# A change to a kernel

A Trainium2 kernel in Tile for eight cores. Each change is traced through the code before it is run; then its result is given, and at the end why.

## The inputs

From the reference program:

~~~python
kernel_name = 'mk_seq_preln_d1_jaxref_r8_daf3a8'
~~~

The reference program's inputs, by name, type and shape, before any split over the cores:

~~~text
L0_attn_x: bfloat16 [1, 2048, 256]
L0_attn_global_tokens: bfloat16 [1, 16, 256]
L0_attn_ln_scale: bfloat16 [256]
L0_attn_ln_bias: bfloat16 [256]
L0_attn_Wq: bfloat16 [256, 256]
L0_attn_Wk: bfloat16 [256, 256]
L0_attn_Wv: bfloat16 [256, 256]
L0_attn_Wo: bfloat16 [256, 256]
L0_ffn_gate_w: bfloat16 [64, 256]
L0_ffn_w_gate: bfloat16 [64, 176, 256]
L0_ffn_w_up: bfloat16 [64, 176, 256]
L0_ffn_w_down: bfloat16 [64, 256, 176]
L0_ffn_sh_gate: bfloat16 [352, 256]
L0_ffn_sh_up: bfloat16 [352, 256]
L0_ffn_sh_down: bfloat16 [256, 352]
~~~

## The kernel

This version passes the check below. Parts that the changes do not touch are left out, as marked.

~~~python
import contextlib
import numpy as np
import ml_dtypes
import concourse.bass as bass
from concourse import mybir
from concourse.kernels.custom_comms.mesh import (
    tile_mesh_allgather_device,
    tile_mesh_alltoall_device,
)
BF = mybir.dt.bfloat16
F32 = mybir.dt.float32
ALU = mybir.AluOpType
ACT = mybir.ActivationFunctionType
AX = mybir.AxisListType
GROUPS = [list(range(8))]
D = 256
NEG = -30000.0
CAP = 32
# ... lines 19 to 25 stand in the diff
    p = np.arange(128)
    ident = np.eye(128, dtype=np.float32)
    upper = (p[:, None] <= p[None, :]).astype(np.float32)
    slot = np.broadcast_to(np.repeat(np.arange(CAP) + 1.0, 8)[None, :], (128, CAP * 8))
# ... lines 30 to 33 left out
    first = mask.copy()
    first[:64, :32] = NEG
    shared = np.concatenate([ident, mask, upper, slot], 1).astype(ml_dtypes.bfloat16)
    before = np.stack([np.broadcast_to((np.arange(8) < c)[None, :], (128, 8)) for c in range(8)])
    percore = np.concatenate([np.stack([first] + [mask] * 7), before], 2).reshape(8 * 128, 120).astype(ml_dtypes.bfloat16)
    return shared, percore
def kernel(tc, ins, outs):
# ... lines 41 to 46 left out
    with contextlib.ExitStack() as st:
        sb = st.enter_context(tc.sbuf_pool(name="sb", bufs=1))
        wk = st.enter_context(tc.sbuf_pool(name="wk", bufs=2))
        pp = st.enter_context(tc.psum_pool(name="pp", bufs=1))
        def mm_tile(name):
            return pp.tile([128, 512], F32, name=name, tag="mm", bufs=7)
# ... lines 53 to 55 left out
        def evac(out_ap, in_ap, eng=None):
            if eng is None:
                flip[0] ^= 1
                eng = "v" if flip[0] else "s"
            if eng == "v":
                nc.vector.tensor_copy(out_ap, in_ap)
            else:
                nc.scalar.copy(out_ap, in_ap)
        xo = sb.tile([128, 2, D], BF, name="xo")
        xh = sb.tile([32, D], BF, name="xh")
        xg = sb.tile([128, D], BF, name="xg")
        pcore = sb.tile([128, 120], BF, name="pcore")
# ... lines 68 to 76 stand in the diff
        nc.gpsimd.dma_start(out=xg[0:16], in_=ins["L0_attn_global_tokens"][0, :, :])
        lnp = sb.tile([128, 2, 2], BF, name="lnp")
        nc.gpsimd.dma_start(out=lnp[:, 0, :], in_=ins["L0_attn_ln_scale"][:].rearrange("(c p) -> p c", p=128))
        nc.gpsimd.dma_start(out=lnp[:, 1, :], in_=ins["L0_attn_ln_bias"][:].rearrange("(c p) -> p c", p=128))
        mask0 = pcore[:, 0:112]
        before = pcore[:, 112:120]
        ident = consts[:, 0:128]
        mask1 = consts[:, 128:240]
        upper = consts[:, 240:368]
        slots = consts[:, 368:624]
        def load_T(name, ap, cols=2):
            t = sb.tile([128, cols, ap.shape[0]], BF, name=name)
# ... lines 89 to 99 left out
        wdA = wdA_[:, 0, :].rearrange("p (e d) -> p e d", e=8)
        wdC = wdC_[:, 0, :].rearrange("p (e d) -> p e d", e=8)
# ... lines 102 to 110 left out
        pid_v = nc.vector.partition_id()
# ... lines 112 to 119 left out
        wkT = sb.tile([128, 2, 16, 32], BF, name="wkT")
        nc.vector.memset(wkT[:], 0.0)
        nc.vector.memset(wqT[:], 0.0)
# ... lines 123 to 130 stand in the diff
        nc.gpsimd.memset(xnh[:], 0.0)
        nc.gpsimd.tensor_copy(lns[:], lnp[:])
# ... lines 133 to 141 stand in the diff
        nc.gpsimd.tensor_copy(identf[:], ident)
        def moments(mv_ap, src, n, tag):
            bs = wk.tile([128, 6], F32, name="bs", tag="bs" + tag)
            nc.vector.bn_stats(out=bs[:n], in_=src)
            nc.vector.bn_aggr(out=mv_ap, in_=bs[:n])
        def rstd(out_ap, var_ap, n, tag, double=False):
            l = wk.tile([128, 3], F32, name="lnv", tag="lnv" + tag)
            w = var_ap.shape[1]
            b = epst[:n, 1:2] if double else epst[:n, 0:1]
            nc.scalar.activation(l[:n, 0:w], var_ap, ACT.Ln, bias=b, scale=1.0 + EPS if double else 1.0)
            nc.scalar.activation(out_ap, l[:n, 0:w], ACT.Exp, scale=-0.5)
        xn = sb.tile([128, 2, D], BF, name="xn")
# ... lines 154 to 168 left out
        def globals_in():
            pst = mm_tile("glob")
# ... lines 171 to 175 left out
        def x_transposes(t):
            for k in range(2):
                pst = tr_tile(f"xtr{t}") if k == 0 else mm_tile(f"xtr{t}")
# ... lines 179 to 181 left out
                if t == 0:
                    nc.tensor.transpose(pb[:, 0:32], xnh[:, ks], ident[:, 0:32])
                else:
                    nc.tensor.transpose(pb[:, 0:32], xn[:, 0, ks], ident[:, 96:128])
                src = bass.AP(pb.tensor, pb.offset, [list(pb.ap[0]), [64, 2], [1, 96]])
                dst = xnb[:, k, 2 * t : 2 * t + 2, 0:96]
                if k == 0:
                    nc.vector.tensor_scalar(out=dst, in0=src, scalar1=lns[:, 0, k : k + 1], scalar2=lns[:, 1, k : k + 1], op0=ALU.mult, op1=ALU.add)
                else:
                    nc.scalar.activation(dst, src, ACT.Identity, bias=lns[:, 1, k : k + 1], scale=lns[:, 0, k : k + 1])
        def make_minus():
            cols = ident.rearrange("p (g e) -> p g e", g=4)[:, :, 16:17].rearrange("p g e -> p (g e)")
            nc.vector.tensor_reduce(out=minus[:], in_=cols, axis=AX.X, op=ALU.add, negate=True)
        kT = [sb.tile([128, 4, 224], BF, name=f"kT{t}") for t in range(2)]
# ... lines 196 to 202 stand in the diff
        reps = [None, None]
        msks = [None, None]
        q1 = [sb.tile([128, 4, 128], BF, name=f"q1_{t}") for t in range(2)]
        q2 = [sb.tile([128, 4, 128], BF, name=f"q2_{t}") for t in range(2)]
        S = [{}, {}]
        masks = [mask0, mask1]
        identb = ident.rearrange("p (b q) -> p b q", b=2).unsqueeze(2).to_broadcast([128, 2, 4, 64])
        def warm(n, cols=512):
            w = mm_tile("warm")
            for i in range(n):
                nc.tensor.matmul(w[:, 0:cols], ones[:, 0:128], ones[:, 0:cols], start=True, stop=True)
        def k_proj(t):
            for cp in range(2):
                ps = mm_tile("kps")
                for c in (2 * cp, 2 * cp + 1):
                    for k in range(2):
                        nc.tensor.matmul(
# ... lines 220 to 224 left out
                            skip_group_check=True,
                        )
                dst = kT[t][:, 2 * cp : 2 * cp + 2, :].rearrange("p c n -> p (c n)")
                if cp:
# ... lines 229 to 235 stand in the diff
                    nc.tensor.matmul(
                        qps[:, c * 128 : (c + 1) * 128],
                        wqT[:, k, 4 * c : 4 * c + 4, :].rearrange("p h e -> p (h e)"),
                        xnb[:, k, 2 * t : 2 * t + 2, 32:96],
                        start=(c == 0 and k == 0),
# ... lines 241 to 247 stand in the diff
            for g in gs:
                S[t]["s1"].append(mm_tile(f"s1_{g}"))
                nc.tensor.matmul(
                    S[t]["s1"][g][:, 0:448], ident, masks[t].unsqueeze(1).to_broadcast([128, 4, 112]), start=True, stop=False, skip_group_check=True
                )
        def s1_scores(t, cs):
            s1 = S[t]["s1"]
            for c in cs:
                for b in range(2):
                    for g in range(4):
                        nc.tensor.matmul(
                            s1[g][64 * b : 64 * b + 64, c * 112 : (c + 1) * 112],
                            q1[t][32 * g : 32 * g + 32, c, 64 * b : 64 * b + 64],
                            kT[t][32 * g : 32 * g + 32, c, b * 112 : (b + 1) * 112],
                            start=False,
                            stop=(c == 3),
                            tile_position=(32 * g, 64 * b),
                            skip_group_check=True,
                        )
        def s1_max(t, gs=(0, 1, 2, 3)):
            for g in gs:
                nc.vector.tensor_reduce(
                    out=mxp[t][:, :, g, 16], in_=S[t]["s1"][g][:, 0:448].rearrange("p (c n) -> p c n", c=4), axis=AX.X, op=ALU.max
                )
# ... lines 272 to 303 left out
        def exps(t, gs=(0, 1, 2, 3)):
            s2 = S[t]["s2"]
            S[t].setdefault("pT", [])
            for g in gs:
                p_ = wk.tile([112, 512], BF, name="pT", tag=f"pT{g}")
                nc.scalar.activation(p_[:], s2[g][0:112, :], ACT.Exp)
                S[t]["pT"].append(p_)
# ... lines 311 to 318 left out
        def pv(t):
            ops = mm_tile("ops")
            o3 = ops[:, 0:272].rearrange("p (h e) -> p h e", h=16)
            for g in range(4):
                for c in range(4):
                    for b in range(2):
                        h = 4 * c + g
                        nc.tensor.matmul(
                            o3[64 * b : 64 * b + 64, h, :],
                            S[t]["pT"][g][:, (b * 4 + c) * 64 : (b * 4 + c) * 64 + 64],
# ... lines 329 to 331 left out
                            tile_position=(0, 64 * b),
                            skip_group_check=True,
                        )
            S[t]["o3"] = o3
        def pv_norm(t):
            o3 = S[t]["o3"]
            rec = wk.tile([128, 16], F32, name="rec", tag="rec")
            nc.vector.reciprocal(rec[:], o3[:, :, 16])
# ... lines 340 to 346 stand in the diff
            for k in range(2):
                nc.tensor.transpose(pst[:, k * 128 : (k + 1) * 128], onf[:, k * 128 : (k + 1) * 128], ident)
            oT = wk.tile([128, 2, 128], BF, name="oT", tag="oT")
            nc.vector.tensor_copy(oT[:], pst[:, 0:256].rearrange("p (k n) -> p k n", k=2))
            S[t]["oT"] = oT
        def o_proj(t):
            yps = mm_tile("yps")
            for k in range(2):
                nc.tensor.matmul(yps[:, 0:256], S[t]["oT"][:, k, :], woT[:, k, :], start=(k == 0), stop=(k == 1))
            nc.vector.tensor_tensor(out=x1[t][:], in0=xr[t][:], in1=yps[:, 0:256], op=ALU.add)
            moments(mvr[t][:], x1[t][:], 128, f"r{t}")
# ... lines 358 to 363 left out
        def router_prep():
            gs = wk.tile([64, 1], F32, name="gs", tag="gs")
            nc.vector.tensor_reduce(out=gs[:], in_=gw_raw[:], axis=AX.X, op=ALU.add)
            gm = wk.tile([64, 1], F32, name="gm", tag="gm")
            nc.vector.tensor_scalar(out=gm[:], in0=gs[:], scalar1=1.0 / D, scalar2=None, op0=ALU.mult)
            gwc = wk.tile([64, D], F32, name="gwc", tag="gwc")
            nc.vector.tensor_scalar(out=gwc[:], in0=gw_raw[:], scalar1=gm[:], scalar2=None, op0=ALU.subtract)
            ps = mm_tile("gwt")
            for k in range(2):
                nc.tensor.transpose(ps[:, k * 64 : k * 64 + 64], gwc[:, k * 128 : (k + 1) * 128], identf[0:64, 0:64])
            nc.vector.tensor_copy(gwT[:], ps[:, 0:128].rearrange("p (k d) -> p k d", k=2))
        def r_transpose(t):
            ps = mm_tile("x1t")
            for k in range(2):
                nc.tensor.transpose(ps[:, k * 128 : (k + 1) * 128], x1[t][:, k * 128 : (k + 1) * 128], identf[:])
# ... lines 379 to 429 stand in the diff
        shT = [sb.tile([128, 2, 352], BF, name=f"shT{z}") for z in range(2)]
        sgT, suT = shT
        sdT = sb.tile([128, 3, D], BF, name="sdT")
        def shared_w(z):
            pst = mm_tile("shw")
            pb = pst[:].bitcast(BF)
            for k in range(2):
                for m, (f0, n) in enumerate(sh):
                    nc.tensor.transpose(pb[:, k * 352 + f0 : k * 352 + f0 + n], sh_raw[0:n, z, m, k * 128 : (k + 1) * 128], ident[0:n, 0:n])
            evac(shT[z][:].rearrange("p k f -> p (k f)"), pb[:, 0:704], "v" if z else "s")
        def shared_wd():
            pst = mm_tile("shd")
            pb = pst[:].bitcast(BF)
            for m, (f0, n) in enumerate(sh):
                for r in range(2):
# ... lines 445 to 452 stand in the diff
                    for k in range(2):
                        nc.tensor.matmul(
                            ps[0:n, z * 256 : (z + 1) * 256],
                            w[:, k, f0 : f0 + n],
                            hT[:, k].rearrange("p t n -> p (t n)"),
                            start=(z == 0 and k == 0),
                            stop=(k == 1),
                            skip_group_check=True,
                        )
                s_ = wk.tile([128, 256], BF, name="shs", tag="shs")
                nc.scalar.activation(s_[0:n], ps[0:n, 0:256], ACT.Silu)
                nc.vector.tensor_tensor(out=ash[0:n, m, :], in0=s_[0:n], in1=ps[0:n, 256:512], op=ALU.mult)
        sd_chunks = [sdT[:, 0, :], sdT[:, 1, :], sdT[0:96, 2, :]]
        owT = [sb.tile([128, 16, 128], BF, name=f"owT{t}") for t in range(2)]
        sel = [sb.tile([128, 8, 64], BF, name=f"sel{t}") for t in range(2)]
        slots4 = slots.rearrange("p (s i) -> p s i", s=CAP).unsqueeze(1)
# ... lines 469 to 480 stand in the diff
            nc.vector.tensor_reduce(out=flag[:], in_=ps[0:1, 0:64], axis=AX.X, op=ALU.max)
            return flag
        def rare_load(flag):
            _, (rv,) = nc.values_load_multi_w_load_instructions(flag[:], min_val=0, max_val=4096)
            return rv
        def rare_fix(rv):
# ... lines 487 to 499 stand in the diff
                            nc.tensor.matmul(
                                bps[:, z * 64 : z * 64 + 64],
                                before[:, o : o + 1].to_broadcast([128, 128]),
                                sel[t][:, o, :],
                                start=(z == 0 and t == 0 and o == 0),
                                stop=(z == 0 and t == 1 and o == 7),
                                skip_group_check=True,
                            )
# ... lines 508 to 514 stand in the diff
                    inn = wk.tile([128, 64], F32, name="inn", tag="inn")
                    nc.vector.tensor_scalar(out=inn[:], in0=posm, scalar1=LIM, scalar2=None, op0=ALU.is_le)
                    nc.vector.tensor_tensor(out=gp[:], in0=gp[:], in1=inn[:], op=ALU.subtract)
                    nc.vector.tensor_tensor(out=wov[:, t, :], in0=gp[:], in1=wf[t][:], op=ALU.mult)
                with tc.For_i(0, 64, 1) as e:
                    fr = [sb.tile([128, 2, D], BF, name=f"fr{z}") for z in range(2)]
                    fT = [sb.tile([128, 2, 176], BF, name=f"fT{z}") for z in range(2)]
                    for z, n_ in enumerate(("L0_ffn_w_gate", "L0_ffn_w_up")):
                        wr = ins[n_][:, :, :].rearrange("e f d -> (e f) d")
                        nc.sync.dma_start(out=fr[z][:, 0, :], in_=wr[bass.ds(e * 176, 128), :])
                        nc.sync.dma_start(out=fr[z][0:48, 1, :], in_=wr[bass.ds(e * 176 + 128, 48), :])
                        pst = mm_tile("fw")
# ... lines 527 to 535 left out
                    pst = mm_tile("fw")
# ... lines 537 to 543 left out
                    for m, n in ((0, 128), (1, 48)):
                        ps = mm_tile("fgu")
                        for z in range(2):
                            for k in range(2):
                                nc.tensor.matmul(
# ... lines 549 to 553 left out
                                    skip_group_check=True,
# ... lines 555 to 557 left out
                        nc.vector.tensor_tensor(out=fa[0:n, m, :], in0=fs[0:n], in1=ps[0:n, 256:512], op=ALU.mult)
                    wcol = sb.tile([128, 2], F32, name="wcol")
                    nc.vector.tensor_copy(wcol[:].unsqueeze(2), wov[:, :, bass.ds(e, 1)])
                    for t in range(2):
                        ps = mm_tile("fy")
                        for m, n in ((0, 128), (1, 48)):
                            nc.tensor.matmul(ps[:, 0:256], fa[0:n, m, t * 128 : (t + 1) * 128], fdT[0:n, m, :], start=(m == 0), stop=(m == 1))
                        nc.vector.scalar_tensor_tensor(out=x1[t][:], in0=ps[:, 0:256], scalar=wcol[:, t : t + 1], in1=x1[t][:], op0=ALU.mult, op1=ALU.add)
        ohm = [sb.tile([128, 8, CAP, 8], BF, name=f"ohm{t}") for t in range(2)]
# ... lines 567 to 578 stand in the diff
                pst = tr_tile("owt")
                for i in range(8):
                    c, qd = 4 * c2 + i // 2, i % 2
                    for e4 in range(4):
                        nc.tensor.transpose(pst[32 * e4 : 32 * e4 + 32, i * 128 : (i + 1) * 128], ow[:, c, :, 4 * qd + e4], ident, tile_position=(0, 32 * e4))
                evac(owT[t][:, 8 * c2 : 8 * c2 + 8].rearrange("p q n -> p (q n)"), pst[:], "s")
        oh = [sb.tile([128, 8, CAP, 8], BF, name=f"oh{t}") for t in range(2)]
        xT = [sb.tile([128, 2, 8, 8 * CAP], BF, name=f"xT{t}") for t in range(2)]
        aA = [sb.tile([128, 8, 256], BF, name=f"aA{t}") for t in range(2)]
        aC = [sb.tile([128, 8, 128], BF, name=f"aC{t}") for t in range(2)]
        recv = {}
# ... lines 590 to 596 stand in the diff
                ps = mm_tile("dps")
# ... lines 598 to 604 stand in the diff
                        skip_group_check=True,
                    )
                evac(
                    xT[t][:, :, :, o * CAP : (o + 1) * CAP].rearrange("p j i s -> p j s i"),
                    ps[:].rearrange("p (j s i) -> p j s i", j=2, s=CAP),
                    eng[o],
                )
        def gate_up(t, ep):
            gA, uA, cgu = mm_tile("gA"), mm_tile("uA"), mm_tile("cgu")
            for dst, w in ((gA, wgT), (uA, wuT)):
                for e2 in range(2):
                    e = 2 * ep + e2
                    for k in range(2):
                        nc.tensor.matmul(
# ... lines 619 to 623 left out
                            skip_group_check=True,
                        )
            for z, w in enumerate((wgT, wuT)):
                for e2 in range(2):
                    e = 2 * ep + e2
                    for k in range(2):
                        for hf in range(2):
                            nc.tensor.matmul(
# ... lines 632 to 636 left out
                                tile_position=(0, 64 * hf),
# ... lines 638 to 645 left out
        def down_mm(t, qd):
            eo = wk.tile([128, 8, D], BF, name="eo", tag="eo")
            banks = {o0: mm_tile("dn") for o0 in (0, 4, 2, 6)}
            for o0, bank in banks.items():
                for oo in range(2):
                    for i in range(4):
                        e = 4 * qd + i
                        nc.tensor.matmul(
                            bank[32 * i : 32 * i + 32, oo * 256 : (oo + 1) * 256],
                            aA[t][0:112, e, (o0 + oo) * CAP : (o0 + oo + 1) * CAP],
                            wdA[0:112, e, :],
                            start=(oo == 0),
                            stop=False,
                            tile_position=(0, 32 * i),
                            skip_group_check=True,
                        )
            for o0 in (0, 2):
                for oo in range(2):
                    for i in range(4):
                        for bank, po in ((banks[o0], 0), (banks[o0 + 4], 64)):
                            e = 4 * qd + i
                            nc.tensor.matmul(
                                bank[32 * i : 32 * i + 32, oo * 256 : (oo + 1) * 256],
                                aC[t][po : po + 64, e, (o0 + oo) * CAP : (o0 + oo + 1) * CAP],
                                wdC[po : po + 64, e, :],
                                start=False,
                                stop=True,
                                tile_position=(po, 32 * i),
                                skip_group_check=True,
                            )
            return eo, banks
        def down_out(t, qd, eb):
            eo, banks = eb
            for o0, eng in ((0, "v"), (4, "s"), (2, "v"), (6, "s")):
                evac(eo[:, o0 : o0 + 2].rearrange("p o d -> p (o d)"), banks[o0][:], eng)
        def down_send(t, qd, eb, cc):
            eo = eb[0]
# ... lines 683 to 693 stand in the diff
            for m in range(3):
                nc.tensor.matmul(fps[:, 0:256], ash[0 : sh[m][1], m, t * 128 : (t + 1) * 128], sd_chunks[m], start=(m == 0), stop=False)
        def final_b(t, qd):
                fps = S[t]["fps"]
                for r in range(8):
                    nc.tensor.matmul(fps[:, 0:256], owT[t][:, 2 * r + qd, :], recv[t, qd][:, r, :], start=False, stop=(qd == 1 and r == 7))
        def final_c(t):
            fps = S[t]["fps"]
            fo = sb.tile([128, D], BF, name=f"fo{t}")
            nc.vector.tensor_tensor(out=fo[:], in0=x1[t][:], in1=fps[:, 0:256], op=ALU.add)
# ... lines 704 to 709 stand in the diff
            warm(8)
            x_norms()
            globals_in()
            s1_mask(0, [0, 1, 2, 3])
            make_minus()
            nc.scalar.copy(wkT[:, :, :, 0:16], cmp_(wkc))
            x_rstd_b()
            x_transposes(0)
            nc.vector.tensor_scalar(out=wqT[:, :, :, 0:16], in0=cmp_(wqc), scalar1=0.25, scalar2=None, op0=ALU.mult)
            x_norm_b()
            warm(2)
            k_proj(0)
            q_proj(0)
            x_transposes(1)
            s1_scores(0, [0, 1, 2, 3])
            s1_max(0)
# ... lines 726 to 729 left out
            s2_mask(0, [3])
            warm(2, 256)
# ... lines 732 to 772 stand in the diff
            gate_up(0, 0)
            o_transpose(1)
            gate_up(0, 1)
# ... lines 776 to 814 stand in the diff
            final_c(0)
            with exchange(1) as cc:
# ... lines 817 to 830 stand in the diff
~~~

## The check

Each version is built for the chip and then run in the instruction-level simulator with its race detector on. The run must end, and the outputs must be finite and agree with the reference within bounds. A version can fail by a data race, a semaphore race, a deadlock, NaN or inf, wrong values, a read of memory that it has not written, or a refusal by the build. The simulator fills memory that was never written with NaN and refuses most reads of bytes that still belong to an earlier tile. Tile gives a tile its slot at its first write; tiles of one tag take their slots in the order in which the code first writes them, while other ready work may be reordered; a deadlock over slots is found when the kernel is built.

## Change 1, to the kernel above

~~~diff
--- before.py
+++ after.py
@@ -19,7 +19,8 @@
 EXPERT_CAP = 384.0
 LIM = float(CAP)
 EPS = 1e-5
-PAY = 322
+POS = 66
+LOW = -(2.0**100)
 def input_shard_spec():
     return {}
 def _constants():
@@ -68,9 +69,9 @@
         consts = sb.tile([128, 624], BF, name="consts")
         pid = nc.sync.partition_id()
         nc.sync.dma_start(out=xo[:], in_=x[0, bass.ds(pid * 256, 256), :].rearrange("(t p) d -> p t d", p=128))
+        nc.sync.dma_start(out=xh[:], in_=x[0, bass.ds((pid * 256 + 2016) % 2048, 32), :])
         nc.scalar.dma_start(out=consts[:, 0:240], in_=cs_dram[:, 0:240])
         pid_a = nc.scalar.partition_id()
-        nc.scalar.dma_start(out=xh[:], in_=x[0, bass.ds((pid_a * 256 + 2016) % 2048, 32), :])
         nc.scalar.dma_start(out=pcore[:], in_=cp_dram[bass.ds(pid_a * 128, 128), :])
         nc.scalar.preload_act_table_set("natural_log_exp_and_others")
         nc.gpsimd.memset(xg[:], 0.0)
@@ -123,8 +124,10 @@
         minus = sb.tile([128, 1], F32, name="minus")
         mxp = [sb.tile([128, 4, 4, 32], BF, name=f"mxp{t}") for t in range(2)]
         v_aug = [sb.tile([112, 2, 16, 17], BF, name=f"vaug{t}") for t in range(2)]
-        send = [sb.tile([128, PAY], BF, name=f"send{t}") for t in range(2)]
-        lg = [sb.tile([128, 72], F32, name=f"lg{t}") for t in range(2)]
+        send_h = [sb.tile([128, D], BF, name=f"sendh{t}") for t in range(2)]
+        send_p = [sb.tile([128, POS], BF, name=f"sendp{t}") for t in range(2)]
+        lg = [sb.tile([128, 64], F32, name=f"lg{t}") for t in range(2)]
+        low = sb.tile([128, 72], BF, name="low")
         m8 = [sb.tile([128, 10], F32, name=f"m8{t}") for t in range(2)]
         lns = sb.tile([128, 2, 2], F32, name="lns")
         xnh = sb.tile([128, D], BF, name="xnh")
@@ -133,9 +136,10 @@
         for t in range(2):
             nc.gpsimd.memset(mxp[t][:], 0.0)
             nc.gpsimd.memset(v_aug[t][:, :, :, 16:17], 1.0)
-            nc.gpsimd.memset(lg[t][:, 64:72], -1e30)
-            nc.gpsimd.memset(m8[t][:, 0:2], -1e30)
-            nc.gpsimd.memset(send[t][:, 320:322], 0.0)
+            nc.gpsimd.memset(m8[t][:, 0:2], LOW)
+            nc.gpsimd.memset(send_p[t][:, 64:66], 0.0)
+        nc.gpsimd.memset(low[:, 0:64], 0.0)
+        nc.gpsimd.memset(low[:, 64:72], LOW)
         nhalf = sb.tile([128, 1], F32, name="nhalf")
         nc.gpsimd.memset(nhalf[:], -0.5)
         identf = sb.tile([128, 128], F32, name="identf")
@@ -196,7 +200,8 @@
         x1 = [sb.tile([128, D], F32, name=f"x1_{t}") for t in range(2)]
         xr = [sb.tile([128, D], F32, name=f"xr{t}") for t in range(2)]
         hT = sb.tile([128, 2, 2, 128], BF, name="hT")
-        every = [sb.tile([128, 8, PAY], BF, name=f"every{t}") for t in range(2)]
+        every_h = [sb.tile([128, 8, D], BF, name=f"everyh{t}") for t in range(2)]
+        every_p = [sb.tile([128, 8, POS], BF, name=f"everyp{t}") for t in range(2)]
         mvr = [sb.tile([128, 2], F32, name=f"mvr{t}") for t in range(2)]
         rsr = [sb.tile([128, 1], F32, name=f"rsr{t}") for t in range(2)]
         gwT = sb.tile([128, 2, 64], F32, name="gwT")
@@ -229,7 +234,7 @@
                     nc.scalar.activation(dst, ps[:, 0:448], ACT.Identity, bias=minus[:], scale=1.0)
                 else:
                     nc.vector.tensor_scalar(out=dst, in0=ps[:, 0:448], scalar1=minus[:], scalar2=None, op0=ALU.add)
-        def q_proj(t):
+        def q_proj(t, eng="s"):
             qps = mm_tile("qps")
             for c in range(4):
                 for k in range(2):
@@ -241,7 +246,7 @@
                         stop=False,
                         skip_group_check=True,
                     )
-            nc.scalar.copy(q1[t][:], qps[:].rearrange("p (c n) -> p c n", c=4))
+            evac(q1[t][:], qps[:].rearrange("p (c n) -> p c n", c=4), eng)
             S[t]["qps"] = qps
         def s1_mask(t, gs):
             S[t].setdefault("s1", [])
@@ -340,7 +345,7 @@
             on = wk.tile([128, 16, 16], BF, name="on", tag="on")
             nc.vector.tensor_tensor(out=on[:], in0=o3[:, :, 0:16], in1=rec[:].unsqueeze(2).to_broadcast([128, 16, 16]), op=ALU.mult)
             S[t]["on"] = on
-            nc.gpsimd.tensor_copy(every[t][:, 0, 0:1], rec[:, 0:1])
+            nc.gpsimd.tensor_copy(every_h[t][:, 0, 0:1], rec[:, 0:1])
         def o_transpose(t):
             onf = S[t]["on"][:].rearrange("p h e -> p (h e)")
             pst = tr_tile("otr")
@@ -379,51 +384,68 @@
             x1T = wk.tile([128, 2, 128], F32, name="x1T", tag="x1T")
             nc.scalar.copy(x1T[:], ps[:, 0:256].rearrange("p (k n) -> p k n", k=2))
             S[t]["x1T"] = x1T
+        def r_h(t, cc):
+            nc.vector.tensor_scalar(out=send_h[t][:], in0=x1[t][:], scalar1=mvr[t][:, 0:1], scalar2=rsr[t][:], op0=ALU.subtract, op1=ALU.mult)
+            S[t]["inc"] = cc.remote_dma_broadcast_einops(every_h[t][:], send_h[t][:], remote_sem=cc.sems[0], repeat="R p f -> S p R f")
+        def r_low(t):
+            lps = mm_tile("lps")
+            nc.tensor.matmul(lps[:, 0:72], ident, low[:], start=True, stop=False, skip_group_check=True)
+            S[t]["lps"] = lps
         def r_logits(t):
-            lps = mm_tile("lps")
+            lps = S[t]["lps"]
             for k in range(2):
-                nc.tensor.matmul(lps[:, 0:64], S[t]["x1T"][:, k, :], gwT[:, k, :], start=(k == 0), stop=(k == 1))
-            nc.vector.tensor_copy(lg[t][:, 0:64], lps[:, 0:64])
-            nc.vector.max(out=m8[t][:, 2:10], in_=lg[t][:, 0:64])
+                nc.tensor.matmul(lps[:, 0:64], S[t]["x1T"][:, k, :], gwT[:, k, :], start=False, stop=(k == 1), skip_group_check=True)
+            nc.vector.max(out=m8[t][:, 2:10], in_=lps[:, 0:64])
             rep = sb.tile([128, 72], F32, name=f"rep{t}")
-            nc.vector.match_replace(out=rep[:], in_to_replace=m8[t][:, 0:8], in_values=lg[t][:], imm_value=-3e30)
+            nc.vector.match_replace(out=rep[:], in_to_replace=m8[t][:, 0:8], in_values=lps[:, 0:72], imm_value=-3e30)
             msk = sb.tile([128, 64], BF, name=f"msk{t}")
             nc.vector.tensor_scalar(out=msk[:], in0=rep[:, 0:64], scalar1=-2e30, scalar2=None, op0=ALU.is_lt)
+            nc.vector.tensor_copy(lg[t][:], lps[:, 0:64])
             reps[t] = rep
             msks[t] = msk
-        def r_positions(t):
+        def r_positions(t, cc):
             cps = mm_tile("cps")
             nc.tensor.matmul(cps[:, 0:64], upper, msks[t][:], start=True, stop=True, skip_group_check=True)
             nc.tensor.matmul(cps[0:64, 64:65], msks[t][:], ones[:, 0:1], start=False, stop=True, skip_group_check=True)
-            nc.vector.tensor_scalar(out=send[t][:, 0:256], in0=x1[t][:], scalar1=mvr[t][:, 0:1], scalar2=rsr[t][:], op0=ALU.subtract, op1=ALU.mult)
-            nc.vector.tensor_tensor(out=send[t][:, 256:320], in0=cps[:, 0:64], in1=msks[t][:], op=ALU.mult)
-            nc.vector.tensor_copy(send[t][0:64, 320:321], cps[0:64, 64:65])
-            tile_mesh_allgather_device(tc, every[t][:], send[t][:], "R p f -> S p R f", replica_groups=GROUPS)
+            nc.vector.tensor_tensor(out=send_p[t][:, 0:64], in0=cps[:, 0:64], in1=msks[t][:], op=ALU.mult)
+            nc.vector.tensor_copy(send_p[t][0:64, 64:65], cps[0:64, 64:65])
+            inc = cc.remote_dma_broadcast_einops(every_p[t][:], send_p[t][:], remote_sem=cc.sems[1], repeat="R p f -> S p R f")
+            cc.wait_inc(cc.sems[0], S[t]["inc"], acquire=[every_h[t][:]])
+            cc.wait_inc(cc.sems[1], inc, acquire=[every_p[t][:]])
+        def gather(t):
+            return tc.collective(replica_groups=GROUPS, shared_outs=[every_h[t][:], every_p[t][:]], sems=2)
         wts = [None, None]
         def weights(t):
             ex = wk.tile([128, 64], F32, name="ex", tag="ex")
             zz = wk.tile([128, 2], F32, name="zz", tag="zz")
             nm = wk.tile([128, 2], F32, name="nm", tag="nm")
-            nc.vector.tensor_scalar(out=nm[:, 0:1], in0=rsr[t][:], scalar1=0.5, scalar2=None, op0=ALU.mult)
-            nc.vector.tensor_scalar(out=nm[:, 1:2], in0=m8[t][:, 2:3], scalar1=rsr[t][:], scalar2=-0.5, op0=ALU.mult, op1=ALU.mult)
+            nc.gpsimd.tensor_scalar(out=nm[:, 0:1], in0=rsr[t][:], scalar1=0.5, scalar2=None, op0=ALU.mult)
+            nc.gpsimd.tensor_scalar(out=nm[:, 1:2], in0=m8[t][:, 2:3], scalar1=rsr[t][:], scalar2=-0.5, op0=ALU.mult, op1=ALU.mult)
             th = wk.tile([128, 64], F32, name="th", tag="th")
             dn = wk.tile([128, 64], F32, name="dn", tag="dn")
-            nc.scalar.activation(th[:], lg[t][:, 0:64], ACT.Tanh, bias=nm[:, 1:2], scale=nm[:, 0:1])
+            nc.scalar.activation(th[:], lg[t][:], ACT.Tanh, bias=nm[:, 1:2], scale=nm[:, 0:1])
+            yield
             nc.vector.tensor_scalar(out=dn[:], in0=th[:], scalar1=-1.0, scalar2=1.0, op0=ALU.mult, op1=ALU.add)
+            yield
             nc.vector.reciprocal(dn[:], dn[:])
+            yield
             nc.vector.scalar_tensor_tensor(out=ex[:], in0=th[:], scalar=1.0, in1=dn[:], op0=ALU.add, op1=ALU.mult, accum_out=zz[:, 0:1])
+            yield
             em = wk.tile([128, 64], F32, name="em", tag="em")
             nc.vector.scalar_tensor_tensor(out=em[:], in0=reps[t][:, 0:64], scalar=-2e30, in1=ex[:], op0=ALU.is_lt, op1=ALU.mult, accum_out=zz[:, 1:2])
+            yield
             den = wk.tile([128, 1], F32, name="den", tag="den")
             nc.vector.scalar_tensor_tensor(out=den[:], in0=zz[:, 0:1], scalar=1e-20, in1=zz[:, 1:2], op0=ALU.mult, op1=ALU.add)
+            yield
             nc.vector.reciprocal(den[:], den[:])
-            w = wk.tile([128, 64], F32, name=f"w{t}", tag=f"w{t}")
+            yield
+            w = wk.tile([128, 64], BF, name=f"w{t}", tag=f"w{t}")
             nc.vector.tensor_scalar(out=w[:], in0=em[:], scalar1=den[:], scalar2=None, op0=ALU.mult)
             wts[t] = w
         def h_transpose(t):
             pst = tr_tile("htr")
             for k in range(2):
-                nc.tensor.transpose(pst[:, k * 128 : (k + 1) * 128], send[t][:, k * 128 : (k + 1) * 128], ident)
+                nc.tensor.transpose(pst[:, k * 128 : (k + 1) * 128], send_h[t][:, k * 128 : (k + 1) * 128], ident)
             nc.vector.tensor_copy(hT[:, :, t, :], pst[:, 0:256].rearrange("p (k n) -> p k n", k=2))
         ash = sb.tile([128, 3, 256], BF, name="ash")
         sh = [(0, 128), (128, 128), (256, 96)]
@@ -445,8 +467,9 @@
                     nc.tensor.transpose(pb[0:n, m * 256 + r * 128 : m * 256 + (r + 1) * 128], sd_raw[:, r, f0 : f0 + n], ident)
             evac(sdT[:, 0:2].rearrange("p m d -> p (m d)"), pb[:, 0:512], "s")
             evac(sdT[0:96, 2, :], pb[0:96, 512:768], "s")
-        def shared_expert(ms):
+        def shared_expert(ms, steps=()):
             for m in ms:
+                next(steps, None)
                 f0, n = sh[m]
                 ps = mm_tile("shgu")
                 for z, w in enumerate((sgT, suT)):
@@ -469,12 +492,12 @@
         def own_flag():
             thr = sb.tile([64, 1], BF, name="thr")
             mx = wk.tile([64, 1], F32, name="ownmax", tag="ownmax")
-            nc.vector.tensor_tensor(out=mx[:], in0=send[0][0:64, 320:321], in1=send[1][0:64, 320:321], op=ALU.max)
+            nc.vector.tensor_tensor(out=mx[:], in0=send_p[0][0:64, 64:65], in1=send_p[1][0:64, 64:65], op=ALU.max)
             nc.vector.tensor_scalar(out=thr[:], in0=mx[:], scalar1=LIM, scalar2=1000.0, op0=ALU.is_gt, op1=ALU.mult)
             return thr
         def rare_flag(thr):
             ps = mm_tile("flag")
-            cols = [thr[:]] + [every[t][0:64, o, 320:321] for t in range(2) for o in range(8)]
+            cols = [thr[:]] + [every_p[t][0:64, o, 64:65] for t in range(2) for o in range(8)]
             for i, c in enumerate(cols):
                 nc.tensor.matmul(ps[0:1, 0:64], c, ident[0:64, 0:64], start=(i == 0), stop=(i == len(cols) - 1))
             flag = sb.tile([1, 1], mybir.dt.int32, name="flag")
@@ -487,13 +510,14 @@
             saved = list(wts)
             with tc.If(rv > int(EXPERT_CAP), preferred_fallthrough_block=False):
                 for t in range(2):
-                    weights(t)
+                    for _ in weights(t):
+                        pass
                     h_transpose(t)
                 wf = list(wts)
                 wts[:] = saved
                 bps = mm_tile("base")
                 for t in range(2):
-                    nc.vector.tensor_scalar(out=sel[t][:], in0=every[t][:, :, 256:320], scalar1=0.5, scalar2=None, op0=ALU.is_gt)
+                    nc.vector.tensor_scalar(out=sel[t][:], in0=every_p[t][:, :, 0:64], scalar1=0.5, scalar2=None, op0=ALU.is_gt)
                 for z in range(2):
                     for t in range(2):
                         for o in range(8):
@@ -508,7 +532,7 @@
                 nc.tensor.matmul(bps[:, 64:128], ones[:, 0:128], msks[0][:], start=False, stop=True, skip_group_check=True)
                 wov = sb.tile([128, 2, 64], F32, name="wov")
                 for t in range(2):
-                    posm = send[t][:, 256:320]
+                    posm = send_p[t][:, 0:64]
                     gp = wk.tile([128, 64], F32, name="gp", tag="gp")
                     nc.vector.tensor_tensor(out=gp[:], in0=bps[:, t * 64 : t * 64 + 64], in1=posm, op=ALU.add)
                     nc.vector.tensor_scalar(out=gp[:], in0=gp[:], scalar1=EXPERT_CAP, scalar2=None, op0=ALU.is_le)
@@ -567,12 +591,10 @@
         v4 = lambda a: a.rearrange("p (c i) -> p c i", c=8).unsqueeze(2)
         def own_onehot(t):
             shp = [128, 8, CAP, 8]
-            nc.vector.tensor_tensor(out=ohm[t][:], in0=v4(send[t][:, 256:320]).to_broadcast(shp), in1=slots4.to_broadcast(shp), op=ALU.is_equal)
+            nc.vector.tensor_tensor(out=ohm[t][:], in0=v4(send_p[t][:, 0:64]).to_broadcast(shp), in1=slots4.to_broadcast(shp), op=ALU.is_equal)
         def combine_weights(t):
-            wv = sb.tile([128, 64], BF, name=f"wv{t}")
-            nc.vector.tensor_copy(wv[:], wts[t][:])
             shp = [128, 8, CAP, 8]
-            nc.vector.tensor_tensor(out=ohm[t][:], in0=ohm[t][:], in1=v4(wv[:]).to_broadcast(shp), op=ALU.mult)
+            nc.vector.tensor_tensor(out=ohm[t][:], in0=ohm[t][:], in1=v4(wts[t][:]).to_broadcast(shp), op=ALU.mult)
         def combine_transposes(t, c2s):
             ow = ohm[t]
             for c2 in c2s:
@@ -590,7 +612,7 @@
         def onehot(t, os_=(0, 2, 4, 6)):
             for o in os_:
                 shp = [128, 2, CAP, 8]
-                pm = every[t][:, o : o + 2, bass.ds(pid_v * 8 + 256, 8)].unsqueeze(2)
+                pm = every_p[t][:, o : o + 2, bass.ds(pid_v * 8, 8)].unsqueeze(2)
                 nc.vector.tensor_tensor(out=oh[t][:, o : o + 2], in0=pm.to_broadcast(shp), in1=slots4.to_broadcast(shp), op=ALU.is_equal)
         def dispatch(t, os_, eng):
             for o in os_:
@@ -598,7 +620,7 @@
                 for j in range(2):
                     nc.tensor.matmul(
                         ps[:, j * 256 : (j + 1) * 256],
-                        every[t][:, o, j * 128 : (j + 1) * 128],
+                        every_h[t][:, o, j * 128 : (j + 1) * 128],
                         oh[t][:, o].rearrange("p s i -> p (s i)"),
                         start=(j == 0),
                         stop=(j == 1),
@@ -683,11 +705,51 @@
             rc, sem = recv[t, qd], cc.sems[qd]
             inc = cc.remote_dma_broadcast_einops(rc[:], eo[:], remote_sem=sem, rearrange="R p S f -> S p R f")
             cc.wait_inc(sem, inc, acquire=[rc[:]])
+        def down_half(t, qd, h):
+            if h == 0:
+                S[t]["eo"] = wk.tile([128, 2, 8, 128], BF, name="eo", tag="eo")
+            cols = slice(h * 128, (h + 1) * 128)
+            banks = [mm_tile("dn") for _ in range(2)]
+            for b, bank in enumerate(banks):
+                for oo in range(4):
+                    for i in range(4):
+                        e = 4 * qd + i
+                        nc.tensor.matmul(
+                            bank[32 * i : 32 * i + 32, oo * 128 : (oo + 1) * 128],
+                            aA[t][0:112, e, (4 * b + oo) * CAP : (4 * b + oo + 1) * CAP],
+                            wdA[0:112, e, cols],
+                            start=(oo == 0),
+                            stop=False,
+                            tile_position=(0, 32 * i),
+                            skip_group_check=True,
+                        )
+            for oo in range(4):
+                for i in range(4):
+                    for b, bank in enumerate(banks):
+                        e = 4 * qd + i
+                        nc.tensor.matmul(
+                            bank[32 * i : 32 * i + 32, oo * 128 : (oo + 1) * 128],
+                            aC[t][64 * b : 64 * b + 64, e, oo * CAP : (oo + 1) * CAP],
+                            wdC[64 * b : 64 * b + 64, e, cols],
+                            start=False,
+                            stop=True,
+                            tile_position=(64 * b, 32 * i),
+                            skip_group_check=True,
+                        )
+            for b, eng in ((0, "v"), (1, "s")):
+                evac(S[t]["eo"][:, h, 4 * b : 4 * b + 4].rearrange("p o d -> p (o d)"), banks[b][:], eng)
+        def half_send(t, h, cc):
+            return cc.remote_dma_broadcast_einops(recv[t, 1][:, h], S[t]["eo"][:, h], remote_sem=cc.sems[1 + h], rearrange="R p S f -> S p R f")
+        def half_wait(t, h, inc, cc):
+            cc.wait_inc(cc.sems[1 + h], inc, acquire=[recv[t, 1][:, h]])
         for t in range(2):
             for qd in range(2):
-                recv[t, qd] = sb.tile([128, 8, D], BF, name=f"rc{t}{qd}")
+                recv[t, qd] = sb.tile([128, 2, 8, 128] if t and qd else [128, 8, D], BF, name=f"rc{t}{qd}")
+        fall_h = sb.tile([128, 2, 8, 128], BF, name="fallh")
         def exchange(t):
-            return tc.collective(replica_groups=GROUPS, shared_outs=[recv[t, 0][:], recv[t, 1][:]], sems=2)
+            if t == 0:
+                return tc.collective(replica_groups=GROUPS, shared_outs=[recv[t, 0][:], recv[t, 1][:]], sems=2)
+            return tc.collective(replica_groups=GROUPS, shared_outs=[recv[t, 0][:], recv[t, 1][:], fall_h[:]], sems=5)
         def final_a(t):
             fps = mm_tile("fps")
             S[t]["fps"] = fps
@@ -704,6 +766,33 @@
             fall = sb.tile([128, 8, D], BF, name=f"fall{t}")
             tile_mesh_allgather_device(tc, fall[:], fo[:], "R p f -> S p R f", replica_groups=GROUPS)
             nc.sync.dma_start(out=out[0, :, :].rearrange("(o t p) d -> t p o d", t=2, p=128)[t], in_=fall[:])
+        def last_a(t):
+            S[t]["fph"] = [mm_tile(f"fps{h}") for h in range(2)]
+            for h in range(2):
+                for m in range(3):
+                    nc.tensor.matmul(
+                        S[t]["fph"][h][:, 0:128], ash[0 : sh[m][1], m, t * 128 : (t + 1) * 128], sd_chunks[m][:, h * 128 : (h + 1) * 128], start=(m == 0), stop=False
+                    )
+        def last_b(t):
+            for h in range(2):
+                for r in range(8):
+                    nc.tensor.matmul(S[t]["fph"][h][:, 0:128], owT[t][:, 2 * r, :], recv[t, 0][:, r, h * 128 : (h + 1) * 128], start=False, stop=False)
+        def last_c(t, h):
+            for r in range(8):
+                nc.tensor.matmul(S[t]["fph"][h][:, 0:128], owT[t][:, 2 * r + 1, :], recv[t, 1][:, h, r, :], start=False, stop=(r == 7))
+        def last_send(t, cc):
+            fo = sb.tile([128, 2, 128], BF, name="foh")
+            incs = []
+            for h in range(2):
+                nc.vector.tensor_tensor(out=fo[:, h], in0=x1[t][:, h * 128 : (h + 1) * 128], in1=S[t]["fph"][h][:, 0:128], op=ALU.add)
+                incs.append(cc.remote_dma_broadcast_einops(fall_h[:, h], fo[:, h], remote_sem=cc.sems[3 + h], repeat="R p f -> S p R f"))
+            for h in range(2):
+                cc.wait_inc(cc.sems[3 + h], incs[h], acquire=[fall_h[:, h]])
+            for h in range(2):
+                nc.sync.dma_start(
+                    out=out[0, :, h * 128 : (h + 1) * 128].rearrange("(o t p) d -> t p o d", t=2, p=128)[t],
+                    in_=fall_h[:, h],
+                )
         ET = mybir.EngineType
         nc.gpsimd.tensor_copy(wdC_[0:64], wdC_[64:128])
         with tc.manual_schedule(engines={ET.PE, ET.Activation, ET.DVE}):
@@ -732,41 +821,40 @@
             s2_scores(0)
             exps(0)
             router_prep()
+            q_proj(1, "v")
             warm(2)
-            q_proj(1)
+            s1_mask(1, [0, 1, 2])
             v_proj(1)
             residual(0)
             residual(1)
             pv(0)
+            s1_mask(1, [3])
+            s1_scores(1, [0, 1, 2, 3])
             pv_norm(0)
-            s1_mask(1, [0, 1])
+            s1_max(1, [0])
             o_transpose(0)
-            s1_mask(1, [2])
+            s1_max(1, [1])
             o_proj(0)
-            s1_mask(1, [3])
+            s1_max(1, [2])
+            r_low(0)
             warm(1)
             r_transpose(0)
-            s1_scores(1, [0, 1, 2, 3])
             r_rstd(0)
-            s1_max(1, [0])
-            r_logits(0)
-            warm(2)
-            r_positions(0)
-            s1_max(1, [1, 2, 3])
+            with gather(0) as cc:
+                r_h(0, cc)
+                r_logits(0)
+                warm(2)
+                r_positions(0, cc)
+            s1_max(1, [3])
             s2_mask(1, [0, 1, 2])
             shared_w(0)
             max_in(1)
             s2_mask(1, [3])
             s2_scores(1)
+            exps(1)
+            own_onehot(0)
             onehot(0)
-            exps(1, [0])
-            dispatch(0, [0, 1], "vs")
-            exps(1, [1])
-            dispatch(0, [2, 3], "  vs")
-            exps(1, [2])
-            dispatch(0, [4, 5], "    vs")
-            exps(1, [3])
-            dispatch(0, [6, 7], "      vs")
+            dispatch(0, range(8), "vsvsvsvs")
             nc.scalar.preload_act_table_set("silu_and_others")
             pv(1)
             pv_norm(1)
@@ -776,39 +864,48 @@
             o_proj(1)
             r_rstd(1)
             h_transpose(0)
-            gate_up(0, 2)
-            r_transpose(1)
-            shared_w(1)
-            gate_up(0, 3)
-            r_logits(1)
-            eo = down_mm(0, 0)
-            r_positions(1)
+            r_low(1)
+            with gather(1) as cc:
+                gate_up(0, 2)
+                r_transpose(1)
+                r_h(1, cc)
+                shared_w(1)
+                gate_up(0, 3)
+                r_logits(1)
+                eo = down_mm(0, 0)
+                r_positions(1, cc)
             down_out(0, 0, eo)
             thr = own_flag()
+            w0 = weights(0)
             with exchange(0) as cc:
                 down_send(0, 0, eo, cc)
                 h_transpose(1)
                 shared_wd()
+                next(w0)
                 eo = down_mm(0, 1)
+                next(w0)
                 down_out(0, 1, eo)
                 down_send(0, 1, eo, cc)
-            shared_expert([0, 1, 2])
             onehot(1, (0, 2))
+            shared_expert([0, 1, 2], w0)
             flag = rare_flag(thr)
             onehot(1, (4, 6))
             rare_fix(rare_load(flag))
             dispatch(1, range(8), "vsvsvsvs")
-            weights(0)
-            own_onehot(0)
+            for _ in w0:
+                pass
             combine_weights(0)
             gate_up(1, 0)
-            weights(1)
+            gate_up(1, 1)
+            w1 = weights(1)
+            next(w1)
             combine_transposes(0, [0])
-            gate_up(1, 1)
             own_onehot(1)
+            for _ in w1:
+                pass
+            gate_up(1, 2)
             combine_weights(1)
             combine_transposes(0, [1])
-            gate_up(1, 2)
             final_a(0)
             final_b(0, 0)
             final_b(0, 1)
@@ -817,14 +914,17 @@
                 eo = down_mm(1, 0)
                 down_out(1, 0, eo)
                 down_send(1, 0, eo, cc)
+                gate_up(1, 3)
                 combine_transposes(1, [0])
-                gate_up(1, 3)
+                down_half(1, 1, 0)
+                i0 = half_send(1, 0, cc)
+                down_half(1, 1, 1)
+                i1 = half_send(1, 1, cc)
+                half_wait(1, 0, i0, cc)
+                half_wait(1, 1, i1, cc)
                 combine_transposes(1, [1])
-                eo = down_mm(1, 1)
-                down_out(1, 1, eo)
-                down_send(1, 1, eo, cc)
-            final_a(1)
-            final_b(1, 0)
-            warm(8, 256)
-            final_b(1, 1)
-            final_c(1)
+                last_a(1)
+                last_b(1)
+                last_c(1, 0)
+                last_c(1, 1)
+                last_send(1, cc)
~~~

### Trace

**Step 1. Hunks in diff order.**
- Constants: `PAY` is replaced by `POS = 66` and `LOW = -(2.0**100)`.
- The `xh` load moves to the sync queue with `pid`.
- `send`/`every` split into `send_h`/`send_p` and `every_h`/`every_p`; `lg` shrinks to 64 columns; `low` is new.
- The memsets follow these names.
- `q_proj` gets an engine argument.
- The `pv_norm` marker writes `every_h`.
- `r_h`, `r_low` and `gather` (two semaphores) are new; `r_logits` reads PSUM directly.
- `weights` becomes a generator; `nm` moves to GpSimd; `w` is BF.
- `shared_expert` steps that generator.
- `own_flag`, `rare_flag`, `rare_fix`, the one-hots and `dispatch` are re-indexed.
- `down_half`, `half_send`, `half_wait`, `last_*`, `fall_h` and five semaphores in `exchange(1)` are new.
- The schedule is reordered.

**Step 2. Moved load.** `(pid * 256 + 2016) % 2048` with `pid = nc.sync.partition_id()`: core 0 reads rows 2016..2047, core 1 reads 224..255, core 7 reads 1760..1791. The register belongs to the issuing engine and is defined two lines earlier. `pid_a` still precedes its remaining use for `pcore`.

**Step 3. Low columns in PSUM.** Is the accumulation sound? `r_low` writes `lps[:, 0:72]` with `start=True`: columns 0..63 get 0, columns 64..71 get -2^100, since ident has a single 1 per column and the other products are zeros. All 72 columns have their written bits set. The two logits matmuls use `start=False` on 0:64, so they add onto zero; 64:72 stay. -2^100 is exact in BF and F32, so `m8[:, 0:2]` matches bit for bit. `match_replace` then replaces two low columns and the top six logits with -3e30. The mask test is `< -2e30`, and -1.27e30 does not satisfy it. The six-expert mask is right.

`max` and `match_replace` each have one PSUM tensor input, read as F32; `in_to_replace` is in SBUF. The Trainium skill's limit of one PSUM tensor input on VectorE is met.

**Step 4. Payload split.** `send_p` columns 0..63 and rows 0..63 of column 64 are written in `r_positions`; the rest of 64:66 is memset. `rare_flag` reads `every_p[t][0:64, o, 64:65]`. `onehot` reads `pid_v * 8` for 8 columns: core 7 reads 56..63, inside 66. `dispatch` and `h_transpose` read `every_h` and `send_h`, full 256 columns. Positions up to 128 are exact in BF. The `cps` pair: the first matmul clears the bank in all four quadrants, and the second, on column 64, finds clear bits and overwrites.

**Step 5. Gather semaphores.** Can one wait be met by the other transfer? `r_h` sends on `cc.sems[0]`, `r_positions` on `cc.sems[1]`, and each wait names its own semaphore, its own increment and its own buffer. The marker write to `every_h` in `pv_norm(t)` precedes `gather(t)`, which lists that buffer in `shared_outs`. `every_p` has no earlier access.

**Step 6. Bank slots, `mm`, seven.** Around tile 1's first scores: `qps` (kept for `max_in`), `s1_0..2`, then `ops` and `s1_3`: six live. `pv_norm(0)` precedes `s1_max(1, [0])` on VectorE and needs only `pv(0)`, already issued on PE. `s1_scores(1)` needs `q1[1]`, copied on VectorE before that. Then `s1_0..2` fall away before `lps`, with `yps` between; live at `x1t`: `qps`, `s1_3`, `lps`, `warm`, `x1t`. `cps` makes at most six or so. In `gather(1)`: `lps` is held over `gate_up(0, 2)` (three), `x1t`, `shw`, `gate_up(0, 3)`; then four `dn` banks plus `cps`. The four `dn` banks wait only for evacuations written earlier. No cycle appears.

**Step 7. Generator across the `If`.** Yields run: tanh; dn; reciprocal; ex; em; den; reciprocal; w. Two `next(w0)` give tanh and dn; the three trips of `shared_expert` give reciprocal, ex, em. Then `rare_fix` calls `weights(0)` and `weights(1)` in the branch, while outer `zz` and `em` still await `den` and `w`. With `bufs=2`, does the branch starve? The outer tile holds one slot of each tag. The branch's tile-0 `em` takes the other and its last reader is the branch's own `w`; tile 1 can take that slot again from the free pool. A strict rotation would ask for the outer slot and close a cycle, but Tile allocates from free slots, so this is a residual risk only. `saved`/`wts[:]` hold None until the outer generator ends, and `combine_weights` comes after that.

`next(steps, None)` on the default tuple would raise, but the only printed call passes `w0`.

**Step 8. `nm` on GpSimd.** Operands `rsr`, `m8`, `nm` are all in SBUF; the two instructions write separate columns, and all operands cover the same partitions, so no core reads another core's partitions. They may queue behind the exchange's wait, yet every core's `down_send(0, 0)` precedes them, so peers do not wait on each other.

**Step 9. Half down projection.** For b=1, oo=3: first pass reads aA slots 7*32..8*32 into columns 384..511; second reads `aC[64:128]` at 96..128. The original mapped origins 4..7 to partition 64 at (o-4)*CAP, the same. For every i, `start` fires at oo=0, once per quadrant and bank; later oo find clear bits and overwrite, then `aC` adds. Could the row tiles collide? Row tile 0 writes only bank 0 and row tile 64 only bank 1 in the interleaved pass; the preceding 112-row pass spans the rows both use. Evacuation covers origins 4b..4b+3, 512 columns.

`eo` is 4096 bytes per partition in both shapes, two slots; tile 1's half buffer takes the slot of `eo` (0,1), whose send was issued in `exchange(0)`.

**Step 10. Final halves.** `recv[1, 1]` is `[128, 2, 8, 128]`; `half_send` moves `[128, 8, 128]` to the same shape. Semaphores: 0 for qd 0, 1 and 2 for halves, 3 and 4 for `fall_h`; none is shared. `last_b` uses `owT` 2r with `recv[1, 0]`, `last_c` uses 2r+1. The two `fps` tiles have separate banks, started at m=0 and stopped at r=7. `gate_up(1, 3)` precedes `down_half`, giving experts 6 and 7. `combine_transposes(1, [0])` and `[1]` fill `owT[1]` before `last_b`. Each output DMA covers 128 columns, after the waits.

**Step 11. Reordered readers.** `own_onehot(0)` writes `ohm[0]` after `r_positions(0)`; `combine_weights(0)` then multiplies by a BF `w`, formerly rounded through `wv`, so values match. Space: 4096+1056 bytes replaces 5152 for `every`; `fall_h` stands in for `fall1`. There is no growth.

**Step 12. Weighing.** No certain fault was found. The riskiest new access is the outer `em`/`zz` held over `rare_fix`, closed by the second slot of the tag, freed by the branch's own `w`. A second risk is the low seed, closed by `start=False` on already set columns. The forecast is a pass, with slot deadlock as the main alternative.

Verdict before the run: it passes the check (chance of passing: 77 in 100).

### Result

The version deadlocked.

~~~text
concourse.bass_interp.DeadlockException: Deadlock detected!
Tile zz_1174 (needed by I-1172, BassTileConditionalBlock from kernel.py::511) is waiting for a slot of tag 'zz' (without tag= or offset=, a tile's tag is its name) of pool 'wk' (bufs=2); only 1 of that tag's slots is held (by zz_1023), but this control-flow block can't start until as many are free as its body uses.
If the tiles on a line above must be live at the same time, raise bufs= for their tag or give some of them another tag.
Core 0, ins I-1338, InstMatmult from kernel.py::621 deadlocked waiting for instruction I-1334, InstMatmult from kernel.py::588 to start in instruction I-1338
Core 0, ins I-1338, InstMatmult from kernel.py::621 deadlocked waiting for instruction I-1172, BassTileConditionalBlock from kernel.py::511 to start in instruction I-1338
Core 0, ins I-1338, InstMatmult from kernel.py::621 deadlocked waiting for instruction I-1220, InstMatmult from kernel.py::524 to start in instruction I-1338
Core 0, ins I-1339, InstMatmult from kernel.py::621 deadlocked waiting for instruction I-1334, InstMatmult from kernel.py::588 to start in instruction I-1339
Core 0, ins I-1339, InstMatmult from kernel.py::621 deadlocked waiting for instruction I-1220, InstMatmult from kernel.py::524 to start in instruction I-1339
Core 0, ins I-1339, InstMatmult from kernel.py::621 deadlocked waiting for instruction I-1338, InstMatmult from kernel.py::621 to start in instruction I-1339
Core 0, ins I-1340, InstTensorCopy from kernel.py::62 deadlocked waiting for instruction I-1338, InstMatmult from kernel.py::621 to complete in instruction I-1340
Core 0, ins I-1340, InstTensorCopy from kernel.py::62 deadlocked waiting for instruction I-1339, InstMatmult from kernel.py::621 to complete in instruction I-1340
Core 0, ins I-1340, InstTensorCopy from kernel.py::62 deadlocked waiting for instruction I-1334, InstMatmult from kernel.py::588 to start in instruction I-1340
[cut]
~~~

## Trying a fix

The message says that conditional block I-1172 needs zz_1174, while zz_1023 holds one of two `zz` slots; the block starts only when all slots its body uses are free. The body calls `weights(0)` and `weights(1)`, so it uses two. The new stepping runs `w0` five times before `rare_fix`, through `em`; the outer `zz` and `em` are read only in `for _ in w0:` after the block. VectorE keeps that order, so block and release wait for each other. Step 7 counted slots inside the body and missed this entry rule. The matmul lines, I-1338 among them, follow from the blocked entry; the list is cut. The repair ends both lives before the block. Draining `w0` there frees `zz` and `em` together, without further slots. `w1` starts after the block and crosses none.

~~~diff
--- before.py
+++ after.py
@@ -891,8 +891,8 @@
             flag = rare_flag(thr)
             onehot(1, (4, 6))
+            for _ in w0:
+                pass
             rare_fix(rare_load(flag))
             dispatch(1, range(8), "vsvsvsvs")
-            for _ in w0:
-                pass
             combine_weights(0)
             gate_up(1, 0)
~~~

With the drain first, the last reads of the outer `zz`, `em` and `den` stand before the block, so both slots of each are free. The outer `w` now crosses it, but tag `w0` has two slots and the body uses one; `saved` restores the outer tile for `combine_weights(0)`. No space is added. The remaining risk is a later bank cycle or a race in the new collectives that the build refusal hid; a pass is likelier. Chance of passing: 77 in 100.

The patched version passed the check.

The pass confirms that ending `w0` before `rare_fix` closes the slot cycle and that the build refusal hid no second fault that the check can see; the patched version was not run on a chip. The patch cures the fault. It gives up placing the last three VectorE instructions of `w0` after the block and `dispatch(1, ...)`; the stepping through `shared_expert` stays. A third slot for each of `zz` and `em` would be another repair by the same count; it was not tried.

## Why change 1 failed

The deciding rule is the message's own: a control-flow block enters only when as many slots of a tag are free as its body uses, those already held by tiles that the body uses aside, even where, as with the two `zz` tiles here, the tiles inside could follow each other through one slot. Before the change, `weights(0)` was called whole after `rare_fix`, so no tile of these tags was live across the block.

On a chip. The build stops while the instructions are being ordered, so no program exists and nothing reaches a chip.

The trace in hindsight. Step 7 found the place and closed it wrongly: "Tile allocates from free slots, so this is a residual risk only." It let the branch's tiles reuse one free slot in turn. Inside one `If` that does not help, because the block is scheduled as a unit. The printed code showed two calls inside the `If`, `bufs=2`, and tiles live from before it to after it. Step 12 repeated the closing, "closed by the second slot of the tag", though it kept slot deadlock as the main alternative.

Step 8's "They may queue behind the exchange's wait" does not hold of `cc.wait_inc` itself, which by default executes nothing and holds no engine.

Step 6 gives no total of live banks for `gather(1)`. The patched version leaves that order unchanged and is accepted.

To carry over. When a change leaves a tile live across a Tile `If`, count the slots of its tag that the body uses as all needed at the block's start, and add those held by tiles that the body does not use, first written before the block and with their last use kept after it by a dependency or, as here, by `manual_schedule`; the sum must fit `bufs`.
